# A change to a kernel

A Trainium2 kernel in raw Bass. Each change is traced through the code before it is run; then its result is given, and at the end why.

## The inputs

From the reference program:

~~~python
kernel_name = 'mk_flamingo_gated_d2_seqx_r4_f7d096'
~~~

The reference program's inputs, by name, type and shape:

~~~text
x: float32 [1, 2048, 256]
ctx_2048: float32 [1, 1601, 512]
mask_BxS2_if0: int32 [1, 1601]
mask_BxS2_ik0: int32 [1, 1601]
g_xattn: float32 [2]
g_ffn: float32 [2]
L0_xattn_W_in: float32 [256, 256]
L0_xattn_b_in: float32 [256]
L0_xattn_g_res: float32 [256]
L0_xattn_g_init: float32 [512]
L0_ffn_router_w: float32 [256, 8]
L0_ffn_router_b: float32 [8]
L0_ffn_w1: float32 [8, 256, 2048]
L0_ffn_w2: float32 [8, 1024, 256]
L1_xattn_b: float32 [1]
L1_ffn_rw1: float32 [256, 1024]
L1_ffn_rb1: float32 [1024]
L1_ffn_rw2: float32 [1024, 8]
L1_ffn_rb2: float32 [8]
L1_ffn_w1: float32 [8, 256, 1024]
L1_ffn_b1: float32 [8, 1024]
L1_ffn_w2: float32 [8, 1024, 256]
L1_ffn_b2: float32 [8, 256]
~~~

## The kernel

This version passes the check below. Parts that the changes do not touch are left out, as marked.

~~~python
from contextlib import ExitStack
import numpy as np
import concourse.bass as bass
from concourse import mybir
F32 = mybir.dt.float32
F32R = mybir.dt.float32r
I32 = mybir.dt.int32
U32 = mybir.dt.uint32
BF16 = mybir.dt.bfloat16
ALU = mybir.AluOpType
ACT = mybir.ActivationFunctionType
AX = mybir.AxisListType
P = 128
D = 256
T = 2048
NC = T // P
S2 = 1601
NK = 13
REM = S2 - 12 * P
E = 8
# ... lines 21 to 31 left out
def constants():
# ... lines 33 to 42 left out
    seg = np.ones((E, 32), np.float32)
# ... lines 44 to 54 left out
class Chain:
    def __init__(self, sem):
        self.sem, self.n = sem, 0
    def step(self, e, made):
        self.n += 1
        made.then_inc(self.sem, 1)
        e.wait_ge(self.sem, self.n)
def build(nc, cst, x, ctx_2048, plen, kmask, g_xattn, g_ffn, W_in, b_in, g_res, g_init, rw0, rb0, w01, w02,
          att_b, rw1, rb1, rw2, rb2, w11, w12, b12, out):
    es = ExitStack()
    with es:
        def sb(name, shape, dt=F32):
            return es.enter_context(nc.sbuf_tensor(name, shape, dt))[:, :]
        def sem(name):
            return es.enter_context(nc.semaphore(name))
        X = sb("X", [P, NC * D]).rearrange("p (c d) -> p c d", d=D)
        WS = [sb(f"WS{i}", [P, 6144]) for i in range(2)]
        KS = sb("KS", [P, E * NK * P], F32R).rearrange("p (h k) -> p h k", h=E)
        V = sb("V", [P, NK * D]).rearrange("p (c d) -> p c d", d=D)
        Z0 = sb("Z0", [P, 4096])
        Z1 = sb("Z1", [P, 4096])
        QS = [sb(f"QS{i}", [P, 2048], F32R).rearrange("p (h q) -> p h q", h=4) for i in range(2)]
        AK = [sb(f"AK{i}", [P, 1024], F32R).rearrange("p (h c) -> p h c", h=8) for i in range(2)]
        AU = [sb(f"AU{i}", [P, 512], F32R).rearrange("p (h c) -> p h c", h=4) for i in range(2)]
        MBH = sb("MBH", [P, 2 * NK], F32R)
        CT = sb("CT", [P, C_N])
# ... lines 81 to 84 left out
        PB = [PQ[:, 512 * i:512 * i + 512] for i in range(4)]
# ... lines 86 to 95 left out
        ident, ones = CT[:, C_ID:C_ID + P], CT[:, C_ONE:C_ONE + P]
        gates, tg, attb, gres = sm(4), sm(4), sm(1), sm(2)
        rw0s, rb0s, rb1s, rw2s, rb2s = sm(16), sm(8), sm(8), sm(64), sm(8)
        ssk, ssv, rs, mb = sm(NK), sm(NK), sm(NK), sm(NK)
        st6, mv, rst, rst2, nh = sm(NC * 6), sm(NC * 2), sm(NC), sm(NC), sm(16)
        flag = sm(4)
# ... lines 102 to 111 left out
        LOH = Z0[:, 2304:2304 + NK * P].rearrange("p (j q) -> p j q", q=P)
        iota128 = CT[:, C_I128:C_I128 + P]
        Win = Z0[:, 0:512].rearrange("p (k n) -> p k n", k=2)
        gIB, bIB = Z0[:, 512:768], Z0[:, 768:1024]
        U3 = [Z0[:, 1024 + 256 * i:1280 + 256 * i] for i in range(3)]
        DR = [Z0[:, 1792 + 256 * i:2048 + 256 * i] for i in range(2)]
        zero = WS[1][:, 3072:5120]
        HIN = [WS[1][:, 256 * i:256 * i + 256] for i in range(4)]
        HT = [WS[1][:, 1024 + 256 * i:1280 + 256 * i] for i in range(4)]
        DG = [WS[1][:, 2048 + 256 * i:2304 + 256 * i] for i in range(4)]
        XN, XT = HIN, HT
        FXL = [Z0[:, 256 * i:256 * i + 256] for i in range(2)]
        FXT = [Z0[:, 512 + 256 * i:768 + 256 * i] for i in range(2)]
        FS = [Z0[:, 1024 + 512 * i:1536 + 512 * i] for i in range(4)]
        FY = [Z0[:, 3072 + 256 * i:3328 + 256 * i] for i in range(2)]
        FB = [Z0[:, 3584 + 256 * i:3840 + 256 * i] for i in range(2)]
        GR = [Z1[:, 256 * i:256 * i + 256] for i in range(8)]
        RW1 = Z0[:, 0:2048].rearrange("p (k n) -> p k n", k=2)
# ... lines 130 to 140 stand in the diff
        LT = Z0[0:8, 2048:2560]
        mean = mv.rearrange("p (c s) -> p c s", s=2)[:, :, 0]
        var = mv.rearrange("p (c s) -> p c s", s=2)[:, :, 1]
        d_plen, d_x, d_cst, d_ctx, d_small = (sem(n) for n in ("d_plen", "d_x", "d_cst", "d_ctx", "d_small"))
        d_clear = [sem("d_clear0"), sem("d_clear1")]
        d_dep = [sem(f"d_dep{i}") for i in range(2)]
        d_dg = [sem(f"d_dg{i}") for i in range(4)]
        d_sc = [[sem(f"d_sc{l}{i}") for i in range(4)] for l in range(2)]
        d_up = [[sem(f"d_up{l}{i}") for i in range(2)] for l in range(2)]
        d_down = [[sem(f"d_down{l}{i}") for i in range(2)] for l in range(2)]
        d_bias = [sem(f"d_bias{i}") for i in range(2)]
        d_xl = [[sem(f"d_xl{l}{i}") for i in range(2)] for l in range(2)]
        d_y = [[sem(f"d_y{l}{i}") for i in range(2)] for l in range(2)]
        d_gr = [[sem(f"d_gr{l}{i}") for i in range(8)] for l in range(2)]
        d_rw1, d_out = sem("d_rw1"), sem("d_out")
        v_pad, p_set, a_tg = sem("v_pad"), sem("p_set"), sem("a_tg")
        v_len, t_plg, v_loh, v_hst, v_cn, v_plug = (sem(n) for n in ("v_len", "t_plg", "v_loh", "v_hst", "v_cn", "v_plug"))
        a_ss, v_pw, p_pw = sem("a_ss"), sem("v_pw"), sem("p_pw")
        v_u, t_dep, v_dep, v_win = sem("v_u"), sem("t_dep"), sem("v_dep"), sem("v_win")
        v_hin, t_hin, a_ht, t_h, v_x1 = sem("v_hin"), sem("t_hin"), sem("a_ht"), sem("t_h"), sem("v_x1")
        v_xn, t_xn, a_xt, t_lg = sem("v_xn"), sem("t_xn"), sem("a_xt"), sem("t_lg")
        v_la, a_ex, v_oh, t_rank, v_pos, v_eid, v_xs = (
            [sem(f"{n}{l}") for l in range(2)] for n in ("v_la", "a_ex", "v_oh", "t_rank", "v_pos", "v_eid", "v_xs"))
        v_flag, t_flag, v_mbh, v_ka, t_ka = (sem(n) for n in ("v_flag", "t_flag", "v_mbh", "v_ka", "t_ka"))
# ... lines 165 to 174 stand in the diff
        vc = Chain(sem("v_own"))
        pc = Chain(sem("p_own"))
# ... lines 177 to 215 stand in the diff
            def turned(ring, key, ins, done):
                b = ring["banks"][ring["n"] % len(ring["banks"])]
                ring["n"] += 1
                bank_of[key] = b
                if ring["free"].get(b):
                    e.wait_ge(*ring["free"][b])
                ring["free"][b] = done
                for i, v in enumerate(ins):
                    t = e.transpose(PB[b][:, i * P:i * P + P], v, ident)
                return t
# ... lines 226 to 228 left out
            e.matmul(PB[1][:, 0:NK], ones, lenf, start=True, stop=True)
            e.matmul(PB[2][:, 0:1], ones[0:1, :], lenf[0:1, 0:1], start=True, stop=True).then_inc(t_plg, 1)
# ... lines 231 to 236 left out
            e.matmul(PB[1][:, 0:NC], ones, hst, start=True, stop=True).then_inc(t_plg, 1)
            for c in range(NK):
                bank = PB[6 + c % 2][:, 0:D]
# ... lines 240 to 242 left out
                t = e.matmul(bank, CT[:, C_L:C_L + P], U3[c % 3], start=True, stop=c == 0)
                if c:
                    t = e.matmul(bank, CT[:, C_L2:C_L2 + P], U3[(c - 1) % 3], start=False, stop=True)
# ... lines 246 to 282 left out
            def ranks(l):
# ... lines 284 to 286 left out
                e.matmul(PB[5][:, 0:n], ones, OH[:, 0:n], start=True, stop=True).then_inc(t_rank[l], 1)
            ranks(0)
            e.wait_ge(v_flag, 1)
            e.matmul(PB[4][0:1, 0:P], flag[:, 0:1], ident, start=True, stop=True).then_inc(t_flag, 1)
            e.wait_ge(v_flag, 2)
            e.matmul(PB[4][:, 0:1], CT[0:1, C_ONE:C_ONE + P], flag[0:1, 1:2], start=True, stop=True).then_inc(t_flag, 1)
            def experts(l, nt, ring, extra):
                up_n = 2 * FF if l == 0 else FF
                def turn_x(i):
                    e.wait_ge(d_xl[l][i % 2], landed(i, 2))
                    turned(ring, ("x", l, i), [FXL[i % 2][:, k * P:k * P + P] for k in range(2)],
                           (a_tr[l], ring["n"] + 1)).then_inc(t_tr[l], 1)
                    bank_of["xt", l, i] = ring["n"]
                def up(c):
                    i, n = divmod(c, 2)
                    w = WS[i % 2][:, 0:2 * up_n].rearrange("p (k n) -> p k n", k=2)
                    if n == 0:
                        e.wait_ge(a_tr[l], bank_of["xt", l, i])
# ... lines 305 to 309 left out
                    for part in range(2 - l):
                        bank = PB[2 * (c % 2) + part] if l == 0 else PB[c % 4]
                        for j in range(4):
                            o = part * FF + (4 * n + j) * P
                            for k in range(2):
                                t = e.matmul(bank[:, j * P:j * P + P], w[:, k, o:o + P], FXT[i % 2][:, k * P:k * P + P],
                                             start=k == 0, stop=k == 1)
                        t.then_inc(t_up[l], 1)
                def down(c):
                    i, n = divmod(c, 2)
                    w = WS[i % 2][:, 4096:6144].rearrange("p (c n) -> p c n", c=8)
# ... lines 321 to 339 left out
            ring0 = {"banks": (4, 5), "n": 0, "free": {4: (v_flag, 3), 5: (v_flag, 3)}}
            def keys(c):
                if c % 2 == 0 and 1 <= c // 2 <= NK:
                    k = c // 2 - 1
                    e.wait_ge(v_ka, k + 1)
                    for f in range(2):
                        t = turned(ring0, ("k", k, f), [AK[k % 2][:, 4 * f + h, :].bitcast(F32) for h in range(4)],
                                   (a_tr[0], ring0["n"] + 1))
                        t.then_inc(t_tr[0], 1)
# ... lines 349 to 426 stand in the diff
                if f == 0 and g:
                    e.wait_ge(v_lt, g)
                e.matmul(PB[6][0:8, :], rw2s[:, 8 * f:8 * f + 8], HR[m % 2], start=f == 0, stop=f == 7).then_inc(t_lm, 1)
            for g in range(4):
                for t4 in range(4):
                    c = 4 * g + t4
                    e.wait_ge(v_xr, c + 1)
                    turned(ring, ("xr", c), [XR[c % 4][:, k * P:k * P + P] for k in range(2)],
                           (v_xg, c + 1)).then_inc(t_xr, 1)
                for f in range(9):
                    if f < 8:
# ... lines 438 to 440 left out
                        if m == 0:
                            e.wait_ge(d_rw1, 16)
                            e.wait_ge(a_p, 416)
                            e.wait_ge(v_rec, 8)
                            e.wait_ge(a_ot, 8)
# ... lines 446 to 454 left out
                for t4 in range(4):
                    c = 4 * g + t4
                    t = e.transpose(PB[7][:, c * E:c * E + E], LT[:, t4 * P:t4 * P + P], ident[0:8, 0:8])
# ... lines 458 to 460 left out
            ring1 = {"banks": (4, 5), "n": 0, "free": {}}
            experts(1, NT1, ring1, lambda c: None)
        @block.vector
        def _(e):
            def stats(c):
                vc.step(e, e.bn_stats(st6[:, 6 * c:6 * c + 6], X[:, c, :]))
                e.bn_aggr(mv[:, 2 * c:2 * c + 2], st6[:, 6 * c:6 * c + 6]).then_inc(vc.sem, 1)
                vc.n += 1
            def inv_std(a=0, b=NC):
                e.wait_ge(vc.sem, vc.n)
                e.tensor_scalar(rst[:, a:b], var[:, a:b], EPS, None, ALU.add).then_inc(v_pw, 1)
            e.memset(CK[:, 12, :], 0.0).then_inc(v_pad, 1)
            e.memset(V[:, 12, :], 0.0).then_inc(v_pad, 1)
# ... lines 474 to 478 left out
            vc.step(e, e.tensor_tensor_scan(hi, ones[:, 0:NK], PB[1][:, 0:NK], 0.0, ALU.mult, ALU.add))
            vc.step(e, e.tensor_tensor(hi, hi, PB[1][:, 0:NK], ALU.subtract))
            vc.step(e, e.tensor_tensor(vv, hi, PB[0][:, 0:NK], ALU.add))
            vc.step(e, e.tensor_single_scalar(hi, lenf, 0.0, ALU.is_equal))
            vc.step(e, e.scalar_tensor_tensor(vv, hi, 4.0e6, vv, ALU.mult, ALU.add))
            vc.step(e, e.tensor_scalar(poi, vv, -1.0, None, ALU.add))
            vc.step(e, e.tensor_single_scalar(poh, poi, 7, ALU.arith_shift_right))
            vc.step(e, e.tensor_copy(hi, poh))
            vc.step(e, e.scalar_tensor_tensor(lo, hi, -float(P), vv, ALU.mult, ALU.add))
            vc.step(e, e.tensor_scalar(lo, lo, -1.0, None, ALU.add))
            e.tensor_tensor(hoh, hi.unsqueeze(2).broadcast_to([P, NK, NC]),
                            iota128[:, 0:NC].unsqueeze(1).broadcast_to([P, NK, NC]), ALU.is_equal)
            e.tensor_tensor(LOH, lo.unsqueeze(2).broadcast_to([P, NK, P]),
                            iota128.unsqueeze(1).broadcast_to([P, NK, P]), ALU.is_equal).then_inc(v_loh, 1)
# ... lines 493 to 496 left out
            vc.step(e, e.tensor_tensor_scan(cn, ones[:, 0:NC], PB[1][:, 0:NC], 0.0, ALU.mult, ALU.add))
            vc.step(e, e.tensor_tensor(cn, cn, PB[1][:, 0:NC], ALU.subtract))
            vc.step(e, e.tensor_tensor(cn, cn, PB[0][:, 0:NC], ALU.add))
            vc.step(e, e.tensor_single_scalar(wrp[:, 0:1], PB[2][:, 0:1], 0.0, ALU.is_equal))
            vc.step(e, e.tensor_single_scalar(wrp[:, 1:2], hst[:, 15:16], 0.0, ALU.is_equal))
            vc.step(e, e.tensor_tensor(wrp[:, 2:3], wrp[:, 0:1], wrp[:, 1:2], ALU.mult))
            e.scalar_tensor_tensor(cn[:, 15:16], CT[:, C_LAST:C_LAST + 1], wrp[:, 2:3], cn[:, 15:16],
                                   ALU.mult, ALU.add).then_inc(v_cn, 1)
            e.wait_ge(v_cn, 1)
            vc.step(e, e.tensor_scalar(tt, cn, 1.0, float(S2 - 1), ALU.subtract, ALU.min))
# ... lines 507 to 510 left out
            vc.step(e, e.tensor_tensor(rs, ssk, ssv, ALU.add))
            e.tensor_scalar(rs, rs, 1.0 / (2 * D), EPS, ALU.mult, ALU.add).then_inc(v_pw, 1)
            e.wait_ge(p_pw, 1)
            vc.step(e, e.tensor_scalar(rs, rs, float(np.float32(np.exp(-0.001))), None, ALU.mult))
            def evac_dep(c):
# ... lines 516 to 518 left out
                e.tensor_tensor(DR[c % 2], PB[6 + c % 2][:, 0:D], bIB, ALU.add).then_inc(v_dep, 1)
            e.wait_ge(d_small, 192)
            for c in range(NK):
                if c >= 3:
                    e.wait_ge(t_dep, c - 1)
                e.scalar_tensor_tensor(U3[c % 3], CK[:, c, :], rs[:, c:c + 1], gIB, ALU.mult, ALU.mult).then_inc(v_u, 1)
# ... lines 525 to 534 left out
            e.tensor_scalar(rst2, rst2, EPS, None, ALU.add).then_inc(v_pw, 1)
            e.wait_ge(p_pw, 3)
            vc.step(e, e.tensor_tensor(rst2, rst2, rst, ALU.mult))
            for k in range(2):
                e.tensor_scalar(Win[:, k, :], Win[:, k, :], gres[:, k:k + 1], None, ALU.mult).then_inc(v_win, 1)
            for c in range(NC + 2):
                if c < NC:
                    if c >= 4:
                        e.wait_ge(t_hin, c - 3)
                    e.tensor_scalar(HIN[c % 4], X[:, c, :], mean[:, c:c + 1], rst2[:, c:c + 1], ALU.subtract,
                                    ALU.mult).then_inc(v_hin, 1)
                b = c - 2
                if 0 <= b < NC:
# ... lines 548 to 552 left out
                    e.scalar_tensor_tensor(X[:, b, :], DG[b % 4], tg[:, 0:1], X[:, b, :], ALU.mult,
                                           ALU.add).then_inc(v_x1, 1)
                    e.wait_ge(v_x1, b + 1)
                    stats(b)
            def route(l, rb, nt, logits):
# ... lines 558 to 572 left out
                if picks == 1:
                    e.tensor_tensor(a3, l3, m1.unsqueeze(2).broadcast_to([P, NC, E]), ALU.subtract).then_inc(v_la[l], 1)
# ... lines 575 to 577 left out
                else:
                    vc.step(e, e.scalar_tensor_tensor(l3, oh[:, 0:NC, :], -3.0e38, l3, ALU.mult, ALU.add))
                    pick(1, m2)
                    e.tensor_tensor(tt, m2, m1, ALU.subtract).then_inc(v_la[l], 1)
# ... lines 582 to 585 left out
                e.tensor_scalar(pr[:, 0:cc], pr[:, 0:cc], tg[:, 2 + l:3 + l], None, ALU.mult).then_inc(v_oh[l], 1)
# ... lines 587 to 595 left out
                vc.step(e, e.tensor_tensor_scan(bi, ones[:, 0:E], nti, 0.0, ALU.mult, ALU.add))
                vc.step(e, e.tensor_tensor(bas, bi, nti, ALU.subtract))
                vc.step(e, e.tensor_scalar(bas, bas, float(P), None, ALU.mult))
                r3 = rk[:, 0:n].rearrange("p (e c) -> p e c", e=E)
                vc.step(e, e.tensor_tensor(r3, r3, bas.unsqueeze(2).broadcast_to([P, E, cc]), ALU.add))
                vc.step(e, e.tensor_tensor(rk[:, 0:n], rk[:, 0:n], OH[:, 0:n], ALU.mult))
                vc.step(e, e.tensor_reduce(pos[:, 0:cc], rk[:, 0:n].rearrange("p (e c) -> p c e", e=E), AX.X, ALU.add))
                e.tensor_copy(posi[:, 0:cc], pos[:, 0:cc]).then_inc(v_pos[l], 1)
                b7 = sc7[:, 0:nt * 7].rearrange("p (t e) -> p t e", e=7)
                vc.step(e, e.tensor_tensor(b7, CT[:, C_IOT:C_IOT + nt].unsqueeze(2).broadcast_to([P, nt, 7]),
                                           bi[:, 0:7].unsqueeze(1).broadcast_to([P, nt, 7]), ALU.is_ge))
                vc.step(e, e.tensor_reduce(mxx[:, 0:nt], b7, AX.X, ALU.add))
# ... lines 608 to 610 left out
            for c in range(NC):
                if c >= 4:
                    e.wait_ge(t_xn, c - 3)
                e.tensor_scalar(XN[c % 4], X[:, c, :], mean[:, c:c + 1], rst[:, c:c + 1], ALU.subtract,
                                ALU.mult).then_inc(v_xn, 1)
# ... lines 616 to 618 left out
            for c in range(NC):
                if c >= 4:
                    e.wait_ge(d_sc[0][c % 4], landed(c - 4, 4))
                e.tensor_scalar(XN[c % 4], X[:, c, :], mean[:, c:c + 1], rst[:, c:c + 1], ALU.subtract,
                                ALU.mult).then_inc(v_xs[0], 1)
            vc.step(e, e.tensor_scalar(mb[:, 0:NK], mski, -MASKED, MASKED, ALU.mult, ALU.add))
            vc.step(e, e.tensor_scalar(mb[:, 0:NK], mb[:, 0:NK], attb[:, 0:1], None, ALU.add))
            vc.step(e, e.tensor_tensor(mb[:, 12:13], mb[:, 12:13], CT[:, C_PAD:C_PAD + 1], ALU.add))
            vc.step(e, e.tensor_copy(MBH[:, 0:NK], mb))
            vc.step(e, e.tensor_tensor(MBH[:, NK:2 * NK], mb, MBH[:, 0:NK].bitcast(F32), ALU.subtract))
            vc.step(e, e.tensor_copy(ssk, mski))
            e.tensor_reduce(flag[:, 0:1], ssk, AX.X, ALU.max).then_inc(v_flag, 1)
            e.wait_ge(t_flag, 1)
            e.tensor_reduce(flag[0:1, 1:2], PB[4][0:1, 0:P], AX.X, ALU.max).then_inc(v_flag, 1)
            e.wait_ge(t_flag, 2)
            e.tensor_scalar(flag[:, 2:3], PB[4][:, 0:1], 32.0 ** -0.5, None, ALU.mult).then_inc(v_flag, 1)
            e.wait_ge(v_flag, 3)
            def experts(l, nt, extra):
                def gated(c):
# ... lines 638 to 640 left out
                    e.tensor_tensor(h, h, PB[2 * (c % 2) + 1], ALU.mult).then_inc(v_h, 1)
                def out_row(i):
# ... lines 643 to 648 left out
                    else:
                        e.wait_ge(d_bias[i % 2], landed(i, 2))
                        e.tensor_tensor(FY[i % 2], y, FB[i % 2], ALU.add).then_inc(v_y[l], 1)
# ... lines 652 to 657 left out
            def keys(c):
                if c % 2 == 1 and c // 2 < NK:
                    k = c // 2
                    a = AK[k % 2]
                    k3 = CK[:, k, :].rearrange("p (h d) -> p h d", h=E)
                    if k == 0:
                        e.wait_ge(p_set, 16)
                    if k >= 2:
                        e.wait_ge(t_tr[0], bank_of["kt", k - 2, 1])
                    e.tensor_copy(a[:, :, 0:32], k3).then_inc(vc.sem, 1)
                    vc.n += 1
                    e.tensor_copy(a[:, :, 32:64], k3)
                    for j, o in ((0, 96), (1, 98)):
                        e.tensor_copy(a[:, :, o:o + 1], MBH[:, j * NK + k:j * NK + k + 1].bitcast(F32)
                                      .unsqueeze(1).broadcast_to([P, E, 1]))
                    e.wait_ge(vc.sem, vc.n)
                    e.tensor_tensor(a[:, :, 64:96], k3, a[:, :, 0:32].bitcast(F32), ALU.subtract).then_inc(v_ka, 1)
            experts(0, NT0, keys)
            def added(g):
                for c in range(4 * g, 4 * g + 4):
                    e.wait_ge(d_gr[0][c % 8], landed(c, 8))
                    e.scalar_tensor_tensor(X[:, c, :], GR[c % 8], pr[:, c:c + 1], X[:, c, :], ALU.mult,
                                           ALU.add).then_inc(v_x2, 1)
# ... lines 681 to 756 stand in the diff
            query_norms(0, 4)
            for i, _ in enumerate(maxima(0)):
                if i in (8, 20, 32):
                    added((i + 4) // 12)
# ... lines 761 to 770 stand in the diff
            for g in range(4):
                for t4 in range(4):
                    c = 4 * g + t4
                    if c >= 4:
                        e.wait_ge(t_xr, c - 3)
                    e.tensor_scalar(XR[c % 4], X[:, c, :], mean[:, c:c + 1], rst[:, c:c + 1], ALU.subtract,
                                    ALU.mult).then_inc(v_xr, 1)
                    e.wait_ge(t_xr, c + 1)
                    if g >= 2:
                        e.wait_ge(t_hr, 8 * (g - 2) + 8)
                    e.tensor_copy(XG[g % 2][:, :, t4 * P:t4 * P + P],
                                  PB[bank_of["xr", c]][:, 0:D].rearrange("p (k q) -> p k q", k=2)).then_inc(v_xg, 1)
# ... lines 783 to 789 left out
            for c in range(NC):
                if c >= 4:
                    e.wait_ge(d_sc[1][c % 4], 2 * landed(c - 4, 4))
                e.tensor_scalar(XR[c % 4], X[:, c, :], mean[:, c:c + 1], rst[:, c:c + 1], ALU.subtract,
                                ALU.mult).then_inc(v_xs[1], 1)
            experts(1, NT1, lambda c: None)
            for c in range(NC):
                for k in range(2):
                    s = (2 * c + k) % 8
                    e.wait_ge(d_gr[1][s], landed(c, 4))
                    e.scalar_tensor_tensor(X[:, c, :], GR[s], pr[:, k * NC + c:k * NC + c + 1], X[:, c, :], ALU.mult,
                                           ALU.add).then_inc(v_x4, 1)
                    e.wait_ge(v_x4, 2 * c + k + 1)
        @block.scalar
        def _(e):
# ... lines 805 to 808 left out
            e.dma_start(V[:, 0:12, :], ctx_2048[0:12 * P, D:2 * D].rearrange("(c p) d -> p c d", p=P)).then_inc(d_ctx, 16)
            e.dma_start(V[0:REM, 12, :], ctx_2048[12 * P:S2, D:2 * D]).then_inc(d_ctx, 16)
            e.dma_start(mski, kmask).then_inc(d_ctx, 16)
            e.wait_ge(d_small, 192)
            e.wait_ge(p_set, 1)
# ... lines 814 to 818 left out
            e.activation(tg, gates, ACT.Tanh).then_inc(a_tg, 1)
            e.wait_ge(d_ctx, 80)
            for c in range(NK):
                e.activation(PB[4][:, 0:D], CK[:, c, :], ACT.Square, accum_out=ssk[:, c:c + 1]).then_inc(a_ss, 1)
                e.activation(PB[5][:, 0:D], V[:, c, :], ACT.Square, accum_out=ssv[:, c:c + 1]).then_inc(a_ss, 1)
# ... lines 824 to 835 left out
            e.activation(la, la, ACT.Exp).then_inc(a_ex[0], 1)
            def experts(l, nt, extra):
                def turn_x(i):
                    e.wait_ge(t_tr[l], bank_of["xt", l, i])
                    if i >= 2:
                        e.wait_ge(t_up[l], (2 - l) * 2 * (i - 1))
                    e.activation(FXT[i % 2], PB[bank_of["x", l, i]][:, 0:D], ACT.Copy).then_inc(a_tr[l], 1)
                def gated(c):
                    i, n = divmod(c, 2)
# ... lines 845 to 849 left out
                    else:
                        for j in range(4):
                            o = 2 * FF + 4 * n + j
                            t = e.activation(FS[c % 4][:, j * P:j * P + P], PB[c % 4][:, j * P:j * P + P], ACT.Silu,
                                             bias=WS[i % 2][:, o:o + 1])
# ... lines 855 to 862 left out
            def keys(c):
                if c % 2 == 0 and 1 <= c // 2 <= NK:
                    k = c // 2 - 1
                    for f in range(2):
                        e.wait_ge(t_tr[0], bank_of["kt", k, f])
                        e.activation(KS[:, 4 * f:4 * f + 4, k * P:k * P + P],
                                     PB[bank_of["k", k, f]].rearrange("p (h k) -> p h k", h=4),
                                     ACT.Copy).then_inc(a_tr[0], 1)
            experts(0, NT0, keys)
            def maxima(n):
                q = QS[n % 2]
                def turn_q(t4):
                    j = 4 * n + t4
                    e.wait_ge(t_q, j + 1)
                    if n >= 2 and t4 == 0:
                        e.wait_ge(t_s, 52 * (n - 1))
                    e.activation(q[:, :, t4 * P:t4 * P + P], PB[bank_of["q", j]].rearrange("p (h k) -> p h k", h=4),
                                 ACT.Copy).then_inc(a_q, 1)
# ... lines 881 to 923 stand in the diff
                if m >= 2:
                    e.wait_ge(t_lm, m - 1)
                e.activation(HR[m % 2], PB[m % 3], ACT.Silu, bias=rb1s[:, f:f + 1]).then_inc(a_hr, 1)
            e.wait_ge(v_la[1], 1)
            e.activation(tt, tt, ACT.Exp).then_inc(a_ex[1], 1)
            experts(1, NT1, lambda c: None)
        @block.gpsimd
        def _(e):
            e.memset(zero, 0.0).then_inc(p_set, 1)
            e.memset(nh, -0.5).then_inc(p_set, 1)
            for t in AK + AU:
                e.memset(t[:, :, 96:128].bitcast(F32), 0.0).then_inc(p_set, 1)
            for t in AU:
                e.memset(t[:, :, 0:96].bitcast(F32), 0.0).then_inc(p_set, 1)
            e.wait_ge(p_set, 8)
            for t in AU:
# ... lines 940 to 947 stand in the diff
            power(rs, 1)
            power(rst, 2)
            power(rst2, 3)
            e.wait_ge(v_plug, 1)
            e.wait_ge(d_dep[0], landed(NK - 1, 2))
            e.wait_ge(d_dep[1], landed(NK - 2, 2))
            for c in range(NC):
                if c >= 4:
                    e.wait_ge(v_x1, c - 3)
                e.indirect_dma_start(DG[c % 4], None, dep_d, bass.IndirectOffsetOnAxis(
                    ap=plugi[:, c:c + 1].bitcast(U32), axis=0)).then_inc(d_dg[c % 4], 16)
            power(rst, 4)
# ... lines 960 to 963 left out
                e.indirect_dma_start(xs0, bass.IndirectOffsetOnAxis(ap=posi[:, c:c + 1].bitcast(U32), axis=0),
                                     XN[c % 4], None).then_inc(d_sc[0][c % 4], 16)
            def fetched(g):
                for c in range(4 * g, 4 * g + 4):
                    if c >= 8:
                        e.wait_ge(v_x2, c - 7)
                    e.indirect_dma_start(GR[c % 8], None, ys0, bass.IndirectOffsetOnAxis(
                        ap=posi[:, c:c + 1].bitcast(U32), axis=0)).then_inc(d_gr[0][c % 8], 16)
# ... lines 972 to 1000 stand in the diff
            for c in range(NC):
                e.wait_ge(v_xs[1], c + 1)
                for k in range(2):
                    j = k * NC + c
                    e.indirect_dma_start(xs1, bass.IndirectOffsetOnAxis(ap=posi[:, j:j + 1].bitcast(U32), axis=0),
                                         XR[c % 4], None).then_inc(d_sc[1][c % 4], 16)
            e.wait_ge(d_y[1][0], landed(NT1 - 1, 2))
            e.wait_ge(d_y[1][1], landed(NT1 - 2, 2))
# ... lines 1009 to 1017 left out
        def _(e):
            e.dma_start(leni, plen).then_inc(d_plen, 16)
            for c in range(0, NC, 4):
                e.dma_start(X[:, c:c + 4, :], x[c * P:(c + 4) * P, :].rearrange("(c p) d -> p c d", p=P)).then_inc(d_x, 16)
# ... lines 1022 to 1036 left out
            def experts(l, nt, xs, ys, w_up, w_down):
                up_n = 4 * FF if l == 0 else 2 * FF + 8
                regs = {}
                def load_up(i):
# ... lines 1041 to 1045 left out
                    e.dma_start(WS[i % 2][:, 0:up_n], w_up[bass.ds(regs[i] * P, P), :]).then_inc(d_up[l][i % 2], 16)
                def load_down(i):
                    if i >= 2:
                        e.wait_ge(t_down[l], 2 * (i - 2) + 2)
                    e.dma_start(WS[i % 2][:, 4096:6144], w_down[bass.ds(regs[i] * P, P), :]).then_inc(d_down[l][i % 2], 16)
# ... lines 1051 to 1055 left out
                def load_x(i):
                    if i >= 2:
                        e.wait_ge(t_tr[l], bank_of["xt", l, i - 2])
# ... lines 1059 to 1088 left out
            for c in range(NC):
                e.wait_ge(v_x4, 2 * c + 2)
                e.dma_start(out[c * P:(c + 1) * P, :], X[:, c, :]).then_inc(d_out, 16)
# ... lines 1092 to 1142 left out
~~~

## The check

Each version is built for the chip and then run in the instruction-level simulator with its race detector on. The run must end, and the outputs must be finite and agree with the reference within bounds. A version can fail by a data race, a semaphore race, a deadlock, NaN or inf, wrong values, a read of memory that it has not written, or a refusal by the build. The simulator fills memory that was never written with NaN and refuses most reads of bytes that still belong to an earlier tile.

## Change 1, to the kernel above

~~~diff
--- before.py
+++ after.py
@@ -130,11 +130,11 @@
         QT = [Z0[:, 2048 + 128 * i:2176 + 128 * i] for i in range(2)]
         REC, OT = Z0[:, 2304:2816], Z0[:, 2816:3328]
         MP = [Z0[:, 3328 + 16 * i:3344 + 16 * i] for i in range(2)]
-        MX, NM = Z0[:, 3360:3364], Z0[:, 3364:3368]
-        RT = Z0[:, 3368:3384]
+        MX = Z0[:, 3360:3364]
         PT = [Z1[:, 512 * i:512 * i + 512] for i in range(8)]
+        PT += [WS[0][:, 2048 + 512 * i:2560 + 512 * i] for i in range(8)]
         ACC = [WS[i][:, 0:2048] for i in range(2)]
-        PIECE = NK * P // 4
+        PIECE = 402
         XR = [Z1[:, 256 * i:256 * i + 256] for i in range(4)]
         XG = [Z1[:, 1024 + 1024 * i:2048 + 1024 * i].rearrange("p (k q) -> p k q", k=2) for i in range(2)]
         HR = [Z1[:, 3072 + 512 * i:3584 + 512 * i] for i in range(2)]
@@ -165,10 +165,10 @@
         t_tr, a_tr, t_up, t_down, v_y = (
             [sem(f"{n}{l}") for l in range(2)] for n in ("t_tr", "a_tr", "t_up", "t_down", "v_y"))
         a_silu, v_h, a_h = sem("a_silu"), sem("v_h"), sem("a_h")
-        v_x2, v_q, t_q, a_q, t_pc, v_pc, v_nm, t_m, a_m = (
-            sem(n) for n in ("v_x2", "v_q", "t_q", "a_q", "t_pc", "v_pc", "v_nm", "t_m", "a_m"))
-        t_s, a_p, p_acc, t_v, v_rec, a_ot, t_rec, v_rt, t_ot, v_ot, v_x3 = (
-            sem(n) for n in ("t_s", "a_p", "p_acc", "t_v", "v_rec", "a_ot", "t_rec", "v_rt", "t_ot", "v_ot", "v_x3"))
+        v_x2, v_qn, p_q, t_q, a_q, t_pc, v_pc, v_m, t_m, a_m = (
+            sem(n) for n in ("v_x2", "v_qn", "p_q", "t_q", "a_q", "t_pc", "v_pc", "v_m", "t_m", "a_m"))
+        t_s, a_p, p_acc, t_v, v_rec, a_ot, v_ot, t_ot, v_x3 = (
+            sem(n) for n in ("t_s", "a_p", "p_acc", "t_v", "v_rec", "a_ot", "v_ot", "t_ot", "v_x3"))
         t_xr, v_xr, v_xg, t_hr, a_hr, t_lm, v_lt, t_lt = (
             sem(n) for n in ("t_xr", "v_xr", "v_xg", "t_hr", "a_hr", "t_lm", "v_lt", "t_lt"))
         v_x4 = sem("v_x4")
@@ -177,39 +177,39 @@
         bank_of = {}
         def landed(i, slots):
             return 16 * (i // slots + 1)
-        def val6(n, kc):
-            return 80 * n + 4 * kc + 4 * (kc // 2)
         def val_done(n, kc, hh):
-            return val6(n, kc) + hh + (5 if kc % 2 else 1)
+            before = 80 * n + 4 * kc + 4 * max(0, (kc - 1) // 2)
+            return before + hh + (5 if kc and kc % 2 == 0 else 1)
         def acc_done(n, kc, hh):
-            return 28 * n + 4 * (kc // 2) + hh + 1
-        def interleaved(maxima, scores, values, attended, into_x, last_stats):
-            late = []
+            return 24 * n + 4 * (max(kc, 1) // 2) + hh + 1
+        def on_pool(kc):
+            return kc == 0 or kc % 2 == 1
+        def interleaved(maxima, scores, values, attended, turned_out, into_x):
             side = iter(())
             for step in range(8 * NK + 1):
                 n, kc = divmod(step, NK)
                 if kc == 0:
-                    for _ in side:
-                        pass
                     side = maxima(n + 1) if n < 7 else iter(())
-                for half in range(2):
-                    if n < 8:
-                        scores(n, kc, 2 * half)
-                        scores(n, kc, 2 * half + 1)
+                    next(side, None)
+                left = (5, 5, 6)[kc % 3] if kc < NK - 1 else 0
+                if n < 8:
+                    for hh in range(4):
+                        scores(n, kc, hh)
+                        if kc:
+                            next(side, None)
+                    for _ in range(left - (4 if kc else 0)):
                         next(side, None)
-                    if step:
-                        m, j = divmod(step - 1, NK)
-                        values(m, j, 6 + half)
-                        next(side, None)
-                        next(side, None)
-                if step and j == NK - 1:
-                    attended(m)
-                    late.append(m)
-                if kc == 3 and late:
-                    into_x(late.pop())
-                    if n == 7:
-                        last_stats()
-            into_x(late.pop())
+                if step:
+                    m, j = divmod(step - 1, NK)
+                    values(m, j)
+                    if j == NK - 1:
+                        attended(m)
+                if kc == 2 and n and n < 8:
+                    turned_out(n - 1)
+                if kc == 3 and n:
+                    into_x(n - 1)
+            turned_out(7)
+            into_x(7)
         block = es.enter_context(nc.Block())
         @block.tensor
         def _(e):
@@ -349,78 +349,76 @@
                         bank_of["kt", k, f] = ring0["n"]
             experts(0, NT0, ring0, keys)
             ring = {"banks": (4, 5, 3), "n": 0, "free": dict(ring0["free"])}
-            count = {"s": 0}
             def maxima(n):
                 hf = n % 2
                 q = QS[n % 2]
                 def turn_q(t4):
                     j = 4 * n + t4
-                    e.wait_ge(v_q, j + 1)
+                    e.wait_ge(p_q, j + 1)
                     turned(ring, ("q", j), [AK[j % 2][:, h, :].bitcast(F32) for h in range(4)],
                            (a_q, j + 1)).then_inc(t_q, 1)
                 def turn_m(t4):
                     j = 4 * n + t4
-                    e.wait_ge(v_nm, j + 1)
+                    e.wait_ge(v_m, j + 1)
                     turned(ring, ("m", j), [AU[j % 2][:, h, :].bitcast(F32) for h in range(4)],
                            (a_m, j + 1)).then_inc(t_m, 1)
+                turn_q(0)
                 yield
-                turn_q(0)
                 for t4 in range(4):
                     e.wait_ge(a_q, 4 * n + t4 + 1)
-                    for h in range(4):
-                        for s in range(4):
-                            r = 16 * (4 * n + t4) + 4 * h + s
-                            b = ring["banks"][ring["n"] % 3]
-                            ring["n"] += 1
-                            bank_of["pc", r] = b
-                            if ring["free"].get(b):
-                                e.wait_ge(*ring["free"][b])
-                            ring["free"][b] = (v_pc, r + 1)
-                            e.matmul(PB[b][:, 0:PIECE], q[:, h, t4 * P:t4 * P + P],
-                                     KS[:, 4 * hf + h, s * PIECE:(s + 1) * PIECE], start=True,
-                                     stop=True).then_inc(t_pc, 1)
-                            if 4 * h + s == 4 and t4:
-                                turn_m(t4 - 1)
-                            if 4 * h + s == 13 and t4 < 3:
-                                turn_q(t4 + 1)
-                            yield
-                yield
-                yield
+                    for i in range(16):
+                        h, s = divmod(i, 4)
+                        r = 16 * (4 * n + t4) + i
+                        b = ring["banks"][ring["n"] % 3]
+                        ring["n"] += 1
+                        bank_of["pc", r] = b
+                        if ring["free"].get(b):
+                            e.wait_ge(*ring["free"][b])
+                        ring["free"][b] = (v_pc, r + 1)
+                        e.matmul(PB[b][:, 0:PIECE], q[:, h, t4 * P:t4 * P + P],
+                                 KS[:, 4 * hf + h, s * PIECE:(s + 1) * PIECE], start=True,
+                                 stop=True).then_inc(t_pc, 1)
+                        if i == 6 and t4 < 3:
+                            turn_q(t4 + 1)
+                        if i == 8 and t4:
+                            turn_m(t4 - 1)
+                        yield
                 turn_m(3)
-                yield
             def scores(n, kc, hh):
-                g = count["s"]
-                count["s"] += 1
+                g = 52 * n + 4 * kc + hh
                 if kc == 0 and hh == 0:
                     e.wait_ge(a_m, 4 * n + 4)
                 if g >= 3:
                     e.wait_ge(a_p, g - 2)
                 e.matmul(PB[g % 3], KS[:, 4 * (n % 2) + hh, kc * P:kc * P + P], QS[n % 2][:, hh, :],
                          start=True, stop=True).then_inc(t_s, 1)
-            def values(n, kc, bank):
+            def summed(n, kc, start, stop, src):
+                for hh in range(4):
+                    e.matmul(PB[7][32 * hh:32 * hh + 32, :], ones[:, 0:32], src(hh), start=start, stop=stop,
+                             tile_position=(0, 32 * hh)).then_inc(t_v, 1)
+            def values(n, kc):
                 hf = n % 2
-                e.wait_ge(a_p, 52 * n + 4 * kc + 4)
+                g = 52 * n + 4 * kc
+                e.wait_ge(a_p, g + 4)
                 if kc == 0 and n:
-                    e.wait_ge(v_rec, n)
                     e.wait_ge(a_ot, n)
-                if bank == 7 and kc % 2 == 0 and kc < NK - 1:
-                    return
                 for hh in range(4):
-                    src = PT[(52 * n + 4 * kc + hh) % 8]
-                    if bank == 7 and kc == NK - 1:
-                        e.wait_ge(p_acc, acc_done(n, kc, hh))
-                        src = ACC[n % 2][:, 512 * hh:512 * hh + 512]
-                    lhs = V[:, kc, (4 * hf + hh) * 32:(4 * hf + hh) * 32 + 32] if bank == 6 else ones[:, 0:32]
-                    e.matmul(PB[bank][32 * hh:32 * hh + 32, :], lhs, src, start=kc == bank - 6, stop=kc == NK - 1,
+                    e.matmul(PB[6][32 * hh:32 * hh + 32, :], V[:, kc, (4 * hf + hh) * 32:(4 * hf + hh) * 32 + 32],
+                             PT[(g + hh) % 16], start=kc == 0, stop=kc == NK - 1,
                              tile_position=(0, 32 * hh)).then_inc(t_v, 1)
-            def into_x(n):
-                e.wait_ge(v_rec, n + 1)
-                turned(ring, ("r", n), [REC[:, j * P:j * P + P] for j in range(4)], (v_rt, n + 1)).then_inc(t_rec, 1)
-                e.wait_ge(a_ot, n + 1)
-                turned(ring, ("o", n), [OT[:, j * P:j * P + P] for j in range(4)], (v_ot, n + 1)).then_inc(t_ot, 1)
+                if not on_pool(kc):
+                    if kc == 2 and n:
+                        e.wait_ge(v_rec, n)
+                    summed(n, kc, kc == 2, False, lambda hh: PT[(g + hh) % 16])
+                if kc == NK - 1:
+                    e.wait_ge(p_acc, acc_done(n, NK - 2, 3))
+                    summed(n, kc, False, True, lambda hh: ACC[n % 2][:, 512 * hh:512 * hh + 512])
+            def turned_out(n):
+                e.wait_ge(v_ot, n + 1)
+                turned(ring, ("o", n), [OT[:, j * P:j * P + P] for j in range(4)], (v_x3, n + 1)).then_inc(t_ot, 1)
             for _ in maxima(0):
                 pass
-            interleaved(maxima, scores, values, lambda n: None, into_x, lambda: None)
+            interleaved(maxima, scores, values, lambda n: None, turned_out, lambda n: None)
             def lm(g, f):
                 m = 8 * g + f
                 e.wait_ge(a_hr, m + 1)
@@ -681,76 +679,47 @@
                     e.wait_ge(v_x2, c + 1)
                     stats(c)
             def query_norms(a, b):
-                vc.step(e, e.tensor_scalar(rst2[:, a:b], rst[:, a:b], flag[:, 2:3], None, ALU.mult))
-            def queries(n, t4):
-                qg, hf = divmod(n, 2)
-                c = 4 * qg + t4
-                j = 4 * n + t4
-                a, qt = AK[j % 2], QT[j % 2]
-                q3 = qt.rearrange("p (h d) -> p h d", h=4)
-                if j >= 2:
-                    e.wait_ge(t_q, j - 1)
-                else:
-                    e.wait_ge(t_tr[0], bank_of["kt", NK - 1, 1])
-                vc.step(e, e.tensor_scalar(qt, X[:, c, hf * P:hf * P + P], mean[:, c:c + 1], rst2[:, c:c + 1],
-                                           ALU.subtract, ALU.mult))
-                if j < 2:
-                    for o, v in ((96, 1.0), (97, 0.0), (98, 1.0), (99, 0.0)):
-                        e.memset(a[:, 0:4, o:o + 1].bitcast(F32), v)
-                e.tensor_copy(a[:, 0:4, 0:32], q3).then_inc(vc.sem, 1)
-                vc.n += 1
-                e.tensor_copy(a[:, 0:4, 64:96], q3)
-                e.wait_ge(vc.sem, vc.n)
-                e.tensor_tensor(a[:, 0:4, 32:64], q3, a[:, 0:4, 0:32].bitcast(F32), ALU.subtract).then_inc(v_q, 1)
-            def negated(j):
+                e.tensor_scalar(rst2[:, a:b], rst[:, a:b], flag[:, 2:3], None, ALU.mult).then_inc(v_qn, 1)
+            def split(j):
                 au = AU[j % 2]
+                mp = MP[j % 2].rearrange("p (h s) -> p h s", s=4)
                 e.wait_ge(v_pc, 16 * j + 16)
                 if j >= 2:
                     e.wait_ge(t_m, j - 1)
-                vc.step(e, e.tensor_reduce(MX, MP[j % 2].rearrange("p (h s) -> p h s", s=4), AX.X, ALU.max))
-                vc.step(e, e.tensor_scalar(NM, MX, -1.0, None, ALU.mult))
-                vc.step(e, e.tensor_copy(au[:, :, 97:98], NM.unsqueeze(2)))
-                e.tensor_tensor(au[:, :, 99:100], NM.unsqueeze(2), au[:, :, 97:98].bitcast(F32),
-                                ALU.subtract).then_inc(v_nm, 1)
+                e.tensor_reduce(MX, mp, AX.X, ALU.max)
+                vc.step(e, e.tensor_reduce(au[:, :, 97:98], mp, AX.X, ALU.max))
+                e.tensor_tensor(au[:, :, 99:100], MX.unsqueeze(2), au[:, :, 97:98].bitcast(F32),
+                                ALU.subtract).then_inc(v_m, 1)
             def maxima(n):
-                queries(n, 0)
                 yield
                 for t4 in range(4):
                     j = 4 * n + t4
                     for i in range(16):
                         r = 16 * j + i
                         e.wait_ge(t_pc, r + 1)
+                        if i == 0 and j >= 2:
+                            e.wait_ge(v_m, j - 1)
                         e.tensor_reduce(MP[j % 2][:, i:i + 1], PB[bank_of["pc", r]][:, 0:PIECE], AX.X,
                                         ALU.max).then_inc(v_pc, 1)
-                        if i == 8 and t4 < 3:
-                            queries(n, t4 + 1)
+                        if i == 15:
+                            split(j)
                         yield
-                    negated(j)
-                yield
-                yield
-                yield
             def attended(n):
                 e.wait_ge(t_v, 80 * n + 80)
-                if n:
-                    e.wait_ge(t_rec, n)
-                e.tensor_copy(REC, PB[7]).then_inc(v_rec, 1)
+                e.reciprocal(REC, PB[7]).then_inc(v_rec, 1)
+                e.wait_ge(v_rec, n + 1)
+                e.wait_ge(a_ot, n + 1)
+                e.tensor_tensor(OT, OT, REC, ALU.mult).then_inc(v_ot, 1)
             def into_x(n):
                 qg, hf = divmod(n, 2)
-                e.wait_ge(t_rec, n + 1)
-                e.reciprocal(RT, PB[bank_of["r", n]].rearrange("p (g d) -> p g d", d=32)[:, :, 0]).then_inc(v_rt, 1)
                 e.wait_ge(t_ot, n + 1)
-                e.wait_ge(v_rt, n + 1)
-                e.tensor_tensor(OT.rearrange("p (g d) -> p g d", d=32),
-                                PB[bank_of["o", n]].rearrange("p (g d) -> p g d", d=32),
-                                RT.unsqueeze(2).broadcast_to([P, 16, 32]), ALU.mult).then_inc(v_ot, 1)
-                e.wait_ge(v_ot, n + 1)
                 v = X[:, 4 * qg:4 * qg + 4, hf * P:hf * P + P]
-                e.scalar_tensor_tensor(v, OT.rearrange("p (c d) -> p c d", c=4), tg[:, 1:2], v, ALU.mult,
+                e.scalar_tensor_tensor(v, PB[bank_of["o", n]].rearrange("p (c d) -> p c d", c=4), tg[:, 1:2], v, ALU.mult,
                                        ALU.add).then_inc(v_x3, 1)
-            def last_stats():
-                e.wait_ge(v_x3, 6)
-                for c in range(NC - 4):
-                    stats(c)
+                if hf:
+                    e.wait_ge(v_x3, n + 1)
+                    for c in range(4 * qg, 4 * qg + 4):
+                        stats(c)
             added(0)
             inv_std(0, 4)
             e.wait_ge(p_pw, 5)
@@ -761,10 +730,7 @@
             inv_std(4, NC)
             e.wait_ge(p_pw, 6)
             query_norms(4, NC)
-            interleaved(maxima, lambda *a: None, lambda *a: None, attended, into_x, last_stats)
-            e.wait_ge(v_x3, 8)
-            for c in range(NC - 4, NC):
-                stats(c)
+            interleaved(maxima, lambda *a: None, lambda *a: None, attended, lambda n: None, into_x)
             inv_std()
             e.wait_ge(p_pw, 7)
             e.wait_ge(t_v, 640)
@@ -881,43 +847,39 @@
                 def turn_m(t4):
                     j = 4 * n + t4
                     e.wait_ge(t_m, j + 1)
-                    e.wait_ge(v_pc, 16 * j + 16)
                     e.activation(q[96:128, :, t4 * P:t4 * P + P],
                                  PB[bank_of["m", j]][96:128, :].rearrange("p (h k) -> p h k", h=4),
                                  ACT.Copy).then_inc(a_m, 1)
+                turn_q(0)
                 yield
-                turn_q(0)
                 for t4 in range(4):
                     for i in range(16):
-                        if i == 4 and t4:
+                        if i == 6 and t4 < 3:
+                            turn_q(t4 + 1)
+                        if i == 8 and t4:
                             turn_m(t4 - 1)
-                        if i == 13 and t4 < 3:
-                            turn_q(t4 + 1)
                         yield
-                yield
-                yield
                 turn_m(3)
-                yield
             def scores(n, kc, hh):
                 g = 52 * n + 4 * kc + hh
                 e.wait_ge(t_s, g + 1)
-                if g >= 8:
-                    m, rest = divmod(g - 8, 52)
+                if g >= 16:
+                    m, rest = divmod(g - 16, 52)
                     k, h = divmod(rest, 4)
                     e.wait_ge(t_v, val_done(m, k, h))
-                    if k % 2 == 0:
+                    if on_pool(k):
                         e.wait_ge(p_acc, acc_done(m, k, h))
                 else:
                     e.wait_ge(v_x2, NC)
-                e.activation(PT[g % 8], PB[g % 3], ACT.Exp).then_inc(a_p, 1)
+                e.activation(PT[g % 16], PB[g % 3], ACT.Exp).then_inc(a_p, 1)
             def attended(n):
                 e.wait_ge(t_v, 80 * n + 80)
                 if n:
-                    e.wait_ge(v_x3, n)
+                    e.wait_ge(t_ot, n)
                 e.activation(OT, PB[6], ACT.Copy).then_inc(a_ot, 1)
             for _ in maxima(0):
                 pass
-            interleaved(maxima, scores, lambda *a: None, attended, lambda n: None, lambda: None)
+            interleaved(maxima, scores, lambda *a: None, attended, lambda n: None, lambda n: None)
             for m in range(32):
                 f = m % 8
                 e.wait_ge(t_hr, m + 1)
@@ -940,8 +902,8 @@
                 e.memset(t[:, :, 96:97].bitcast(F32), 1.0).then_inc(p_set, 1)
                 e.memset(t[:, :, 98:99].bitcast(F32), 1.0).then_inc(p_set, 1)
             for t in AK:
-                e.memset(t[:, :, 97:98].bitcast(F32), 1.0).then_inc(p_set, 1)
-                e.memset(t[:, :, 99:100].bitcast(F32), 1.0).then_inc(p_set, 1)
+                e.memset(t[:, :, 97:98].bitcast(F32), -1.0).then_inc(p_set, 1)
+                e.memset(t[:, :, 99:100].bitcast(F32), -1.0).then_inc(p_set, 1)
             def power(v, n):
                 e.wait_ge(v_pw, n)
                 e.tensor_tensor(v, v, nh[:, 0:v.shape[1]], ALU.pow).then_inc(p_pw, 1)
@@ -972,29 +934,59 @@
             e.wait_ge(d_y[0][0], landed(NT0 - 1, 2))
             e.wait_ge(d_y[0][1], landed(NT0 - 2, 2))
             e.wait_ge(v_y[0], NT0)
+            def queries(j):
+                n, t4 = divmod(j, 4)
+                qg, hf = divmod(n, 2)
+                c = 4 * qg + t4
+                a, qt = AK[j % 2], QT[j % 2]
+                q3 = qt.rearrange("p (h d) -> p h d", h=4)
+                e.wait_ge(v_qn, 2 if qg else 1)
+                if j < 2:
+                    e.wait_ge(t_tr[0], bank_of["kt", NK - 1, 1])
+                    for o, v in ((96, 1.0), (97, 0.0), (98, 1.0), (99, 0.0)):
+                        e.memset(a[:, 0:4, o:o + 1].bitcast(F32), v)
+                else:
+                    e.wait_ge(t_q, j - 1)
+                pc.step(e, e.tensor_scalar(qt, X[:, c, hf * P:hf * P + P], mean[:, c:c + 1], rst2[:, c:c + 1],
+                                           ALU.subtract, ALU.mult))
+                e.tensor_copy(a[:, 0:4, 64:96], q3)
+                pc.step(e, e.tensor_copy(a[:, 0:4, 0:32], q3))
+                e.tensor_tensor(a[:, 0:4, 32:64], q3, a[:, 0:4, 0:32].bitcast(F32), ALU.subtract).then_inc(p_q, 1)
             fetched(0)
             fetched(1)
             power(rst[:, 0:4], 5)
+            queries(0)
+            queries(1)
             fetched(2)
             fetched(3)
+            queries(2)
+            queries(3)
             power(rst[:, 4:NC], 6)
+            queries(4)
+            queries(5)
+            def maxima(n):
+                yield
+                for t4 in range(4):
+                    for i in range(16):
+                        if i == 6 and t4 < 3 and 4 * n + t4 + 3 < 32:
+                            queries(4 * n + t4 + 3)
+                        yield
+                if 4 * n + 6 < 32:
+                    queries(4 * n + 6)
             def scores(n, kc, hh):
-                if kc % 2:
+                if not on_pool(kc) or kc == 0:
                     return
                 g = 52 * n + 4 * kc + hh
                 acc = ACC[n % 2][:, 512 * hh:512 * hh + 512]
                 e.wait_ge(a_p, g + 1)
-                if kc == 0:
+                if kc == 1:
                     if n >= 2:
-                        e.wait_ge(t_v, val6(n - 2, NK - 1) + 4 + hh + 1)
-                    e.tensor_copy(acc, PT[g % 8]).then_inc(p_acc, 1)
+                        e.wait_ge(t_v, 80 * (n - 1))
+                    e.tensor_tensor(acc, PT[(g - 4) % 16], PT[g % 16], ALU.add).then_inc(p_acc, 1)
                 else:
                     e.wait_ge(p_acc, acc_done(n, kc - 2, hh))
-                    e.tensor_tensor(acc, acc, PT[g % 8], ALU.add).then_inc(p_acc, 1)
-            for n in range(8):
-                for kc in range(NK):
-                    for hh in range(4):
-                        scores(n, kc, hh)
+                    e.tensor_tensor(acc, acc, PT[g % 16], ALU.add).then_inc(p_acc, 1)
+            interleaved(maxima, scores, lambda *a: None, lambda n: None, lambda n: None, lambda n: None)
             power(rst, 7)
             e.wait_ge(v_pos[1], 1)
             e.wait_ge(d_clear[1], 80)
~~~

### Trace

1. Hunks in order.
- Buffers: NM and RT dropped; PT grows to 16 slots, slots 8..15 in `WS[0][:, 2048:6144]`; PIECE 416 becomes 402.
- Semaphores: v_qn, p_q, v_m added; v_q, v_nm, t_rec, v_rt dropped.
- Helpers: new val_done, acc_done, on_pool, interleaved.
- Tensor: maxima reordered (ring banks 4, 5, 3); values writes PB[6] and PB[7]; turned_out replaces into_x.
- Vector: queries removed; split, attended (reciprocal, OT×REC), into_x with stats.
- Scalar: a v_pc wait dropped from turn_m; PT modulo 16; attended waits on t_ot.
- GpSimd: AK columns 97 and 99 set to -1; queries moved here; accumulation into ACC on odd kc.

2. Generator pacing. `left` over kc 0..11 sums to 4×16 = 64, plus one `next` at kc 0, so 65 per n. The tensor maxima has 65 yields, and `turn_m(3)` follows the last. At kc = 12, `if kc: next(side, None)` fires four more times, so the tail runs. PIECE: 4×402 = 1608 ≥ 1601, inside the 1664 columns of KS, so every real key is covered.

3. t_v counts. Per n: 13×4 value matmuls, 6×4 sums at kc 2..12 even, 4 for ACC, total 80, matching `80 * n + 80` and 640. val_done(0,2,0) = 8+0+5 = 13: the kc 2 values give 9..12 and the first sum 13. val_done(0,3,0) = 12+4+1 = 17, correct. val_done(0,12,0) = 48+20+5 = 73: before kc 12 stand 48+20 = 68, values give 69..72, sums 73..76, correct.

4. p_acc counts. kc 1,3,…,11 give 24 per n. acc_done(n,1,h) = 24n+h+1, which also serves k = 0, since kc 1 reads `PT[(g - 4) % 16]`. acc_done(n,11,3) = 24n+24. The `a_p, g + 1` wait covers slot g−4 as well. The ACC rewrite waits on `t_v, 80 * (n - 1)`, the end of n−2. PB[7] starts at kc 2 after `v_rec, n`, and each hh has its own quadrant. The counts agree.

5. PT slots 8..15 in WS[0]. The first write is at g = 8, after `v_x2, NC`, which follows fetched and `v_y[0], NT0`, so the layer-0 experts are finished. The sync waits before the layer-1 loads into WS[0] are left out.

6. QT and AK on GpSimd. Does `pc.step(e, e.tensor_scalar(qt, ...))` for j overwrite QT[j%2] while j−2's last `tensor_tensor` still reads q3? `t_q, j - 1` implies p_q ≥ j−1, which that instruction raises, so the order holds. The memsets and the 64:96 copy carry no increment of their own, but precede the p_q instruction on the same partitions. rst2 is read under v_qn 1 for qg 0 and v_qn 2 otherwise.

7. Deadlock in the GpSimd prologue? queries(2) needs t_q ≥ 1, available after p_q 1. queries(3) needs t_q ≥ 2 from turn_q(1) at r = 6, which needs v_pc up to about 4. Vector reaches that before added(1) at i = 8, and fetched(1) is already issued. fetched(3) needs v_x2 up to 8, which is added(1), and stands before queries(2). Vector must therefore pass i = 8, that is r = 7, with `t_pc, 8`. Tensor order: r = 6 matmul, turn_q(1) (p_q 2, already given), r = 7. Bank order: q0→4, r0→5, r1→3, r2→4, …; nothing there needs queries(2) before r = 22. added(2) at i = 20 (r = 19) needs fetched(2), which is issued. The prologue does not lock here.

8. End of the prologue. queries(4) needs v_qn 2, t_q ≥ 3; vector raises v_qn 2 after maxima(0) and p_pw 6, and `power(rst[:, 4:NC], 6)` precedes queries(4). qg for j = 4 is 0, so only v_qn 1 is needed. queries(5) needs t_q ≥ 4, given in maxima(0). GpSimd maxima(0) is never run; side = maxima(1) issues 7, 8, 9 and then 10. Step 9 follows the gap.

9. j = 6. Prologue covers 0..5. maxima(1): `4 * n + t4 + 3` gives 7, 8, 9, and the tail `4 * n + 6` gives 10. maxima(2) gives 11, 12, 13, 14. Up to maxima(7): 31 at t4 = 0, the rest excluded by `< 32`. queries(6) would come from maxima(0)'s tail, but `interleaved` only builds `maxima(n + 1)`, and the GpSimd block has no `for _ in maxima(0)` loop. queries(6) is never issued. Total p_q increments: 6 + 4×6 + 1 = 31, while tensor turn_q for j = 31 waits for `p_q, 32`.

10. What happens first? queries(7) waits for `t_q, 6`, the transpose of j = 5, issued at i = 6 of t4 = 0 in tensor maxima(1); p_q is 6, so it passes. queries(7) then writes AK[1] and QT[1] and raises p_q to 7. Tensor turn_q for j = 6 waits for `p_q, 7`, passes on that increment, and transposes AK[0], which still holds query tile 4. From there each transpose j reads the slot last written by queries(j−2), or by queries(j+0) depending on timing.

11. Is there an unordered pair? queries(8) writes AK[0] after `t_q, 7`, the transpose of j = 6, so that read is ordered before the write. It raises p_q to 8. Tensor j = 7 waits for p_q 8 and reads AK[1], written by queries(7), ordered. queries(9) writes AK[1] after t_q 8 and raises p_q to 9. Tensor j = 8 waits for p_q 9 and reads AK[0] from queries(8). This corrects the end of step 10: from j = 7 the data is right, with each transpose waiting for queries(j+1). Can queries(j+1) always come? It waits for `t_q, j`, the transpose of j−1, already done. So no race arises on AK; only tile 6 is stale.

12. Does the shift lock earlier through program position? Tensor turn_q(j = 8) stands at step n = 1, kc = 0, and needs queries(9), issued at t4 = 2 of GpSimd maxima(1) during n = 0. Tensor j = 9 (i = 6, t4 = 0 of maxima(2)) needs queries(10), the tail at kc = 12 of n = 0. Tensor j = 6 (t4 = 1, i = 6) needs queries(7) at t4 = 0. j = 7 (t4 = 2) needs queries(8) at t4 = 1. GpSimd stays a tile ahead, and its a_p waits concern scores issued earlier on tensor. The run advances to j = 30, met by queries(31), p_q = 31. turn_q for j = 31, at t4 = 2, i = 6 of maxima(7), waits for 32, which never arrives. Tensor stops and all other engines wait behind it.

13. Remaining places before that point. MP reuse is guarded by `v_m, j - 1`. MX is written without a step of its own, then `vc.step` on the following reduce precedes the read; its rewrite follows `v_pc, 16 * j + 16` but no wait on v_m j, with sixteen ops in between and v_pc raised after the previous split on the in-order queue. OT: scalar rewrite waits for `t_ot, n`, which implies v_ot n. REC: the next reciprocal follows `t_ot` in into_x(n−1). queries for hf = 1 read `mean` of chunk c well before stats at into_x(2qg+1), ordered through t_q and t_ot. The scalar turn_m without the v_pc wait: t_m j+1 implies v_m j+1 and hence v_pc 16j+16. GpSimd queries touch only SBUF.

14. Weighing. The missing queries(6) leaves p_q at 31 against a wait for 32 on every schedule. The stale tile 6 would give wrong values, but the run does not end to show them. A detector report on the same-engine MX or memset accesses is possible but not established. The forecast is a deadlock at tensor turn_q for j = 31.

Verdict before the run: it deadlocks (chance of passing: 3 in 100).

### Result

The version deadlocked.

~~~text
DeadlockException: Deadlock detected!
simulate(): machine quiescent with 52 timeline(s) still parked — deadlock:
  core 0 I-12211: parked on SemWait { wait: SyncWait { sync_type: semaphore, id: 225, ant_name: Some("a_p"), wait_mode: sem_ge_imm, wait_value: Some(68), wait_reg: None }, receive_overhead_ns: 8 }
  core 0 I-13751: parked on SemWait { wait: SyncWait { sync_type: semaphore, id: 193, ant_name: Some("v_eid1"), wait_mode: sem_ge_imm, wait_value: Some(1), wait_reg: None }, receive_overhead_ns: 0 }
  core 0 I-2358: parked on SemWait { wait: SyncWait { sync_type: semaphore, id: 232, ant_name: Some("v_x3"), wait_mode: sem_ge_imm, wait_value: Some(1), wait_reg: None }, receive_overhead_ns: 29 }
  core 0 I-7690: parked on SemWait { wait: SyncWait { sync_type: semaphore, id: 219, ant_name: Some("t_pc"), wait_mode: sem_ge_imm, wait_value: Some(147), wait_reg: None }, receive_overhead_ns: 7 }
[cut]
~~~

## Trying a fix

Tensor waits for `v_x3` 1 and vector for `t_pc` 147; the list is cut. Sixteen pieces precede `turned_out(0)` at n = 1, kc = 2. At kc = 3 pieces 144 and 145 take the other two ring banks; 146 returns to the bank of ("o", 0), free only at v_x3 1. Vector calls `into_x(0)` under `if kc == 3 and n:`, after that step's five pieces, so it awaits piece 146 first. `scores(1, 3, 3)`, g = 67, stays unissued: GpSimd's `a_p` 68. The new `if kc == 2 and n and n < 8:` ahead of `if kc == 3 and n:` set it off. The read must precede kc 3's pieces; moving it to kc 2 keeps three banks. Step 9's missing `queries(6)` is a separate fault: 31 `p_q` increments against 32. It belongs after `queries(5)`.

~~~diff
--- before.py
+++ after.py
@@ -207,5 +207,5 @@
                 if kc == 2 and n and n < 8:
                     turned_out(n - 1)
-                if kc == 3 and n:
+                if kc == 2 and n:
                     into_x(n - 1)
             turned_out(7)
@@ -965,4 +965,5 @@
             queries(4)
             queries(5)
+            queries(6)
             def maxima(n):
                 yield
~~~

At the end of kc 2 vector has reduced all pieces through 143, so `into_x(0)` needs only the already placed transpose, and bank reuse can proceed. `queries(6)` waits for `t_q` 5, which tensor reaches at its first interleaved `next` with `p_q` 5 already given; the total becomes 32. The remaining risks are a hidden race around the shared scratch, the left-out waits, or value bounds, but the printed counts agree. Chance of passing: 85 in 100.

The patched version passed the check.

The pass confirms that both edits together end the deadlock; neither was tested alone, and the patched version was not run on a chip. The patch cures both faults. "The read must precede kc 3's pieces" is too strong: it need only precede vector's wait for piece 146, so a call between pieces 145 and 146 would also do. Vector gives up reducing 144 and 145 ahead of `into_x(0)`.

## Why change 1 failed

An engine waiting on a semaphore cannot reach a later increment in its own program; the rule comes from the code. The earlier kernel took and released the bank at one point of `interleaved`, with no piece between. The second rule: a wait above the total of all increments never passes. A chip would hang too: the Trainium skill, "Debugging Trainium Hangs", names unsatisfiable semaphore waits as a cause of hangs.

The trace in hindsight. The outcome was reached by a wrong cause. Step 9 decided it: its missing `queries(6)` is real by count but lies later (not run alone), and the patched version supplies it.

Step 12, "The run advances to j = 30", is false: tensor stops at r = 146, in tile j = 9. Step 14, "deadlock at tensor turn_q for j = 31", is false for the same reason. No step followed the ring bank taken by `turned_out`. Step 5 rested on left-out sync waits. The doubts over MX and the memsets gave no report in the patched version, which left those lines as they were.

To carry over. When a change moves the taking of a ring bank and its release to different points of an interleaved schedule, count the ring allocations between them. The releasing instruction must stand in its engine's program before any wait of that engine that needs the allocation that reuses the bank, or anything that can only come after it. When work is split between a prologue and generators, list the indices that each part issues and compare their total with the last wait.
